# A change to a kernel

A Trainium2 kernel in raw Bass. Each change is traced through the code before it is run; then its result is given, and at the end why.

## The inputs

The reference program's inputs, by name, type and shape:

~~~text
x: float32 [3125, 64]
src: int32 [50000]
dst: int32 [50000]
edge_attr_64: float32 [50000, 64]
edge_type_8: int32 [50000]
edge_weight: float32 [50000]
L0_gnn_W1: float32 [128, 192]
L0_gnn_b1: float32 [128]
L0_gnn_W2: float32 [128, 384]
L0_gnn_b2: float32 [128]
L0_gnn_W3: float32 [64, 384]
L0_gnn_b3: float32 [64]
L1_gnn_W1: float32 [8, 64, 64]
L1_gnn_root1: float32 [64, 64]
L1_gnn_b1: float32 [64]
L1_gnn_W2: float32 [8, 64, 64]
L1_gnn_root2: float32 [64, 64]
L1_gnn_b2: float32 [64]
L2_gnn_W1: float32 [64, 64]
L2_gnn_b1: float32 [64]
L2_gnn_W2: float32 [64, 64]
L2_gnn_b2: float32 [64]
L3_gnn_W1_msg: float32 [128, 64]
L3_gnn_b1_msg: float32 [64]
L3_gnn_W1_app: float32 [128, 64]
L3_gnn_b1_app: float32 [64]
L3_gnn_W2_msg: float32 [128, 64]
L3_gnn_b2_msg: float32 [64]
L3_gnn_W2_app: float32 [128, 64]
L3_gnn_b2_app: float32 [64]
~~~

## The kernel

This version passes the check below. Parts that the changes do not touch are left out, as marked.

~~~python
from contextlib import ExitStack
import concourse.bass as bass
from concourse import mybir
FP32 = mybir.dt.float32
BF16 = mybir.dt.bfloat16
I32 = mybir.dt.int32
ALU = mybir.AluOpType
ACT = mybir.ActivationFunctionType
AX = mybir.AxisListType
P = 128
NODES = 3125
EDGES = 50000
F = 64
HID = 128
# ... lines 15 to 17 left out
NB = -(-NODES // P)
FULLB = NODES // P
LASTN = NODES - FULLB * P
ROWS = NB * P
COLS = EDGES // P
TAIL = EDGES - COLS * P
EC = COLS + 1
SENT = NB * P
GRP = 8
RING = 4
TILES = -(-((EDGES + NB * (P - 1)) // P + 1) // (GRP * RING)) * GRP * RING
ITERS = TILES // (GRP * RING)
GPP = TILES // GRP
# ... lines 31 to 36 left out
assert SSTEPS * 2 * SCOL == COLS
DCOL = 16
DSTEPS = TILES // (2 * DCOL)
assert DSTEPS * 2 * DCOL == TILES
# ... lines 41 to 51 stand in the diff
BANK = 512
NG = 5
GB = NB // NG
assert NG * GB == NB
# ... lines 56 to 60 left out
GATHERS = [n for n, q in enumerate(PASSES) if not q.get("dense")]
DENSE = [n for n, q in enumerate(PASSES) if q.get("dense")]
# ... lines 63 to 68 stand in the diff
    "tag3": dict(k=[HID], d=3 * F, d2=0),
    "rgcn1": dict(k=[F], d=TYPES * F, d2=F),
# ... lines 71 to 83 left out
def gnn_kernel(nc, a, out):
    ctx = ExitStack()
    with ctx:
        def sb(name, shape, dt=FP32):
            return ctx.enter_context(nc.sbuf_tensor(name, shape, dt))
        def sem(name):
            return ctx.enter_context(nc.semaphore(name))
# ... lines 91 to 94 left out
        adj = dram("adj", ((NB + 1) * P, ROWS))
        adj_n = dram("adj_n", ((NB + 1) * P, ROWS))
# ... lines 97 to 99 left out
        iota_f = sb("iota_f", [P, P])
        part_i = sb("part_i", [P, 1], I32)
        part_f = sb("part_f", [P, 1])
        ident = sb("ident", [P, P])
# ... lines 104 to 113 left out
        sel_ring = sb("sel_ring", [P, RING, GRP, P])
        flat_sel = sel_ring[:, :, :, :].rearrange("p s g c -> p (s g c)")
        work = flat_sel[:, 0:9 * TILES].rearrange("p (n c) -> p n c", n=9)
        blk_f, key_f = work[:, 0, :], work[:, 1, :]
# ... lines 118 to 126 stand in the diff
        adj_ring = big[:, :].rearrange("p (j c) -> p j c", j=NCH)
        slot_ring = sb("slot_ring", [P, 2, DCOL], I32)
        tot = sb("tot", [P, NB + 1])
        base = sb("base", [P, NB + 1])
# ... lines 131 to 134 left out
        blk64 = sb("blk64", [1, TILES], I32)
# ... lines 136 to 144 left out
        place_i = sb("place_i", [1, PATCHES], I32)
        row_src = sb("row_src", [P, TILES], I32)
        row_typed = sb("row_typed", [P, TILES], I32)
        loc_dst = sb("loc_dst", [P, TILES])
# ... lines 149 to 160 left out
        p_w, p_blk, p_id, p_iota, p_trash, p_tmp = (
            area[:, o + n * PATCHES:o + (n + 1) * PATCHES] for n in range(6))
        o = NB * TYPES * F
        p_src, p_loc, p_keep = (area[:, o + n * PATCHES:o + (n + 1) * PATCHES] for n in range(3))
        p_iota_i = p_tmp.bitcast(I32)
# ... lines 166 to 172 left out
        xf = nodes("xf", HID)
        agg = nodes("agg", HID)
        h1 = area[:, 0:NB * HID].rearrange("p (b d) -> p b d", b=NB)
        hop = area[:, NB * HID:2 * NB * HID].rearrange("p (b d) -> p b d", b=NB)
        part = area[:, 2 * NB * HID:3 * NB * HID].rearrange("p (b d) -> p b d", b=NB)
# ... lines 178 to 187 stand in the diff
        mean = sb("mean", [P, NB])
# ... lines 189 to 191 left out
        cnt = sb("cnt", [P, NB])
        has = sb("has", [P, NB])
        inv = [sb(f"inv{k}", [P, NB]) for k in range(2)]
# ... lines 195 to 208 left out
        b_msg = [sb(f"b_msg{k}", [P, F]) for k in range(2)]
# ... lines 210 to 216 stand in the diff
        MSG0 = 6 * BANK
        pool_steps = sem("pool_steps")
        sp_steps = sem("sp_steps")
        pe_steps = sem("pe_steps")
# ... lines 221 to 229 left out
        cleared_n = sem("cleared_n")
# ... lines 231 to 236 stand in the diff
        ranked = sem("ranked")
# ... lines 238 to 249 left out
        chosen_read = sem("chosen_read")
# ... lines 251 to 261 stand in the diff
        table_stored = sem("table_stored")
# ... lines 263 to 266 left out
        sel_ready = sem("sel_ready")
        summed = sem("summed")
        acc_done = sem("acc_done")
        acc_saved = sem("acc_saved")
# ... lines 271 to 295 left out
        block = ctx.enter_context(nc.Block())
        @block.sync
        def _(sp):
# ... lines 299 to 353 left out
            def load_chunks(table, c0):
                for c in range(MCH):
                    if c0 + c >= 2:
                        sp.wait_ge(chunk_used, c0 + c - 1)
# ... lines 358 to 368 left out
            sp.wait_ge(scattered[1], D_USED[1])
# ... lines 370 to 388 stand in the diff
                        sp.wait_ge(adj_used, b * NCH + (NB * NCH * n + j + 1))
                        sp.dma_start(adj_ring[:, j, :], matrix[bass.ds(b * P, P), j * CHB * P:(j + 1) * CHB * P])\
                            .then_inc(adj_in[j], 16)
            for n in range(ND):
# ... lines 393 to 400 stand in the diff
                sp.wait_ge(table_made, g + 1)
                staged = wide if PASSES[n].get("typed") else t64[:, :, :]
                sp.dma_start(tables[n].rearrange("(p b) d -> p (b d)", p=P), staged.rearrange("p b d -> p (b d)"))\
                    .then_inc(table_stored, 16)
# ... lines 405 to 412 stand in the diff
                            sp.wait_ge(summed, i * RING + (GPP * g + s + 1))
                            sp.dma_start(attr_ring[:, s, :, :],
                                         edge_table[:, bass.ds(i * (RING * GRP) + s * GRP, GRP), META:REC])\
# ... lines 416 to 421 left out
        def _(pool):
            nc.gpsimd.iota(iota_i[:, :], pattern=[[1, P]], base=0, channel_multiplier=0).then_inc(iota_made, 1)
            nc.gpsimd.iota(part_i[:, :], pattern=[[0, 1]], base=0, channel_multiplier=1).then_inc(iota_made, 1)
            nc.gpsimd.iota(tile0_i[:, :], pattern=[[P, TILES]], base=0, channel_multiplier=0).then_inc(iota_made, 1)
# ... lines 426 to 429 left out
            pool.wait_ge(filled_s, 16 * len(fill_parts(TILES)))
            with pool.Fori(0, SSTEPS) as i:
                for h in range(2):
                    pool.wait_ge(slots_ready, i * 2 + h + 1)
                    pool.wait_ge(attr_in[h], i * 16 + 16)
                    pool.sem_inc(pool_steps, 1)
# ... lines 436 to 443 left out
            with pool.Fori(0, DSTEPS) as i:
                for h in range(2):
                    pool.wait_ge(slots_ready, i * 2 + (2 * SSTEPS + 1 + h + 1))
                    pool.wait_ge(attr_in[h], i * 16 + (a0[h] + 16))
                    pool.sem_inc(pool_steps, 1)
                    for j in range(DCOL):
# ... lines 450 to 457 stand in the diff
                with pool.Fori(0, ITERS) as i:
                    for s in range(RING):
                        pool.wait_ge(idx_ready, i * RING + (g0 + s + 1))
                        pool.sem_inc(pool_steps, 1)
# ... lines 462 to 467 left out
        def _(pe):
# ... lines 469 to 493 left out
            choose([src_t, shift_t, loc_t, w_t])
# ... lines 495 to 513 stand in the diff
                q = PASSES[n]
                banks = -(-NB * (HID if q.get("dense") else F) // BANK)
                for k in range(banks):
                    last = nc.tensor.matmul(ps[:, k * BANK:(k + 1) * BANK], zeros[:, 0:P], zeros[:, :],
# ... lines 518 to 524 stand in the diff
                nc.tensor.matmul(ps[:, 0:1], zeros[:, 0:P], zeros[:, 0:1],
# ... lines 526 to 562 stand in the diff
                if n:
                    pe.wait_ge(acc_saved, n)
                zero_acc(n)
                with pe.Fori(0, NB) as b:
                    for j in range(NCH):
                        pe.wait_ge(adj_in[j], b * 16 + 16 * (NB * m + 1))
                        for k in range(CHB):
                            c = (j * CHB + k) * P
                            last = nc.tensor.matmul(ps[:, c:c + P], adj_ring[:, j, k * P:(k + 1) * P],
                                                    of[:, bass.ds(b, 1), :].rearrange("p a d -> p (a d)"),
                                                    start=False, stop=False, skip_group_check=True)
                        last.then_inc(adj_used, 1)
                close_pass()
            def sum_group(n, i, s):
# ... lines 577 to 585 stand in the diff
                    pe.wait_ge(att_relu, i * RING + (l0 + s + 1))
                else:
                    pe.wait_ge(gathered[s], i * (16 * GRP) + 16 * GRP * (ITERS * GATHERS.index(n) + 1))
                pe.wait_ge(sel_ready, i * RING + (g + s + 1))
# ... lines 590 to 593 left out
                last.then_inc(summed, 1)
            def turn_attr(l, i, s, first=False):
                n = NPASS - 2 + l
                pe.wait_ge(att_loaded[s], i * 16 + 16 * (ITERS * l + 1))
                if not first:
                    pe.wait_ge(att_ready, i * RING + (GPP * l + s))
                pe.sem_inc(pe_steps, 1)
# ... lines 601 to 612 left out
            def run_pass(n):
# ... lines 614 to 632 left out
                else:
                    m = GATHERS.index(n)
# ... lines 635 to 641 stand in the diff
                    steps(ITERS - 1, last=True)
                close_pass()
            def project(name, inputs, weights, bias=None, weights2=None):
# ... lines 645 to 647 left out
                for g in range(NG):
# ... lines 649 to 662 left out
                    for b in range(GB):
                        for c0, w, bi, dd in ((b * pitch, weights, bias, d), (SECOND0 + b * F, weights2, None, F)):
                            if w is None:
                                continue
                            for k, (wk, kd) in enumerate(zip(w, q["k"])):
                                last = nc.tensor.matmul(ps[:, c0:c0 + dd], xT[0:kd, k, b * P:(b + 1) * P], wk,
                                                        start=k == 0, stop=k + 1 == len(w) and bi is None,
                                                        skip_group_check=True)
                            if bi is not None:
                                last = nc.tensor.matmul(ps[:, c0:c0 + dd], ones[0:1, :], bi, start=False, stop=True,
                                                        skip_group_check=True)
# ... lines 674 to 710 left out
        def _(act):
            def make_records(i, h, waited, n=SCOL):
# ... lines 713 to 717 left out
                nc.scalar.copy(slot_ring[:, h, 0:n], slot_i[0][:, c]).then_inc(slots_ready, 1)
# ... lines 719 to 722 left out
            with act.Fori(1, SSTEPS) as i:
                for h in range(2):
# ... lines 725 to 749 stand in the diff
                    for u in range(2 * NCH):
# ... lines 751 to 757 stand in the diff
                    for k, kd in enumerate(q["k"]):
# ... lines 759 to 763 left out
                        nc.scalar.copy(xT[0:kd, k, :], ps[0:kd, TR0:TR0 + GB * P]).then_inc(turned_sb, 1)
# ... lines 765 to 767 left out
            def attr_out(l, i, s, first=False):
                act.wait_ge(att_turned, i * RING + (GPP * l + s + 1))
                if not first:
                    act.wait_ge(att_projected, i * RING + (GPP * l + s))
                nc.scalar.copy(attrT, ps[0:F, ATT0:ATT0 + GRP * P]).then_inc(att_ready, 1)
# ... lines 773 to 807 left out
        def _(dve):
            done = [0]
            def step(ins):
                ins.then_inc(dve_step, 1)
                done[0] += 1
                dve.wait_ge(dve_step, done[0])
            v = nc.vector
            v.memset(src_i[:, COLS:EC], SENT).then_inc(fill_made, 1)
            v.memset(dst_i[:, COLS:EC], SENT).then_inc(fill_made, 1)
            v.memset(typ_i[:, COLS:EC], 0).then_inc(fill_made, 1)
            v.memset(ew[:, COLS:EC], 0.0).then_inc(fill_made, 1)
# ... lines 819 to 830 left out
            step(v.tensor_copy(iota_f[:, :], iota_i[:, :]))
            step(v.tensor_copy(part_f[:, :], part_i[:, :]))
            v.tensor_copy(tile0_f[:, :], tile0_i[:, :])
# ... lines 834 to 840 stand in the diff
                    v.tensor_scalar(eq[:, bass.ds(b, 1), :].rearrange("p a c -> p (a c)"), blk_f[:, 0:n],
                                    iota_f[:, bass.ds(b, 1)], None, ALU.is_equal).then_inc(dve_step, 1)
                    dve.wait_ge(dve_step, b + (done[0] + 1))
                    row = eq[:, bass.ds(b, 1), :].rearrange("p a c -> p (a c)")
                    v.tensor_tensor_scan(cum[:, bass.ds(b, 1), :].rearrange("p a c -> p (a c)"), row, row, 0.0,
                                         ALU.add, ALU.bypass)
                done[0] += NB + 1
                dve.drain()
                v.tensor_copy(tot[:, :], cum[:, :, n - 1]).then_inc(totals_made, 1)
                dve.wait_ge(totals_summed, k + 1)
                step(v.tensor_scalar(padded_i[:, :], ps[:, BANK:BANK + NB + 1], float(P - 1), None, ALU.add))
                step(v.tensor_scalar(padded_i[:, :], padded_i[:, :], 7, 7, ALU.logical_shift_right,
                                     ALU.logical_shift_left))
                step(v.tensor_copy(padded_f[:, :], padded_i[:, :]))
                step(v.tensor_tensor_scan(start[:, :], padded_f[:, :], padded_f[:, :], 0.0, ALU.add, ALU.bypass))
                step(v.tensor_tensor(start[:, :], start[:, :], padded_f[:, :], ALU.subtract))
                step(v.scalar_tensor_tensor(base[:, :], ps[:, 0:NB + 1], -1.0, start[:, :], ALU.add, ALU.add))
                with dve.Fori(0, NB + 1) as b:
                    c = cum[:, bass.ds(b, 1), :].rearrange("p a c -> p (a c)")
                    v.scalar_tensor_tensor(c, c, base[:, bass.ds(b, 1)],
                                           eq[:, bass.ds(b, 1), :].rearrange("p a c -> p (a c)"),
                                           ALU.add, ALU.mult)
                dve.drain()
                step(v.tensor_reduce(blk_f[:, 0:n], cum.rearrange("p b c -> p c b"), AX.X, ALU.add))
                step(v.tensor_copy(slot_i[k][:, :], blk_f[:, 0:n]))
# ... lines 866 to 875 left out
            def rows_of(to):
                v.scalar_tensor_tensor(to, low_i[:, :], float(NB), blk_i[:, :], ALU.mult, ALU.add)
            def place_of(to, ids):
                step(v.tensor_scalar(to, blk_i[:, :], float(NB - 1), float(-P), ALU.min, ALU.mult))
# ... lines 880 to 886 stand in the diff
                v.tensor_copy(key_f[:, c * MT:(c + 1) * MT], chunk[c % 2][:, :, 1]).then_inc(chunk_used, 1)
# ... lines 888 to 894 stand in the diff
            v.engine_nop().then_inc(ranked, 1)
            with dve.Fori(0, DSTEPS) as i:
# ... lines 897 to 917 left out
            def banks(m):
# ... lines 919 to 957 left out
            v.engine_nop().then_inc(chosen_read, 1)
# ... lines 959 to 966 left out
            step(v.scalar_tensor_tensor(p_tmp[r], p_blk[r], float(P), p_tmp[r], ALU.mult, ALU.add))
            step(v.tensor_scalar(p_blk[r, 0:PATCHES - 1], p_keep[r, 1:PATCHES], -1.0, 1.0, ALU.mult, ALU.add))
            step(v.memset(p_blk[r, PATCHES - 1:PATCHES], 1.0))
# ... lines 970 to 1005 stand in the diff
            step(v.tensor_copy(xf[:, :, 0:F], x[:, :, :]))
            v.engine_nop().then_inc(hop_in, 1)
            def prepare(n, i, s):
                q = PASSES[n]
                g = GPP * GATHERS.index(n) + s
# ... lines 1011 to 1020 stand in the diff
                    prepare(n, 0, 0)
                    prepare(n, 0, 1)
                    def steps(i, last=False):
                        for s in range(RING):
# ... lines 1025 to 1027 left out
                            dve.wait_ge(gathered[s], i * (16 * GRP) + 16 * GRP * (ITERS * GATHERS.index(n) + 1))
                            dve.wait_ge(att_projected, i * RING + (GPP * l + s + 1))
# ... lines 1030 to 1032 left out
                    with dve.Fori(0, ITERS - 1) as i:
                        steps(i)
                    steps(ITERS - 1, last=True)
# ... lines 1036 to 1044 stand in the diff
                        for s in range(RING):
                            if not (last and s >= RING - 2):
                                ni, ns = (i, s + 2) if s + 2 < RING else (i + 1, s + 2 - RING)
# ... lines 1048 to 1058 stand in the diff
                dve.wait_ge(acc_done, n + 1)
            def sums(n):
                return ps[:, 0:NB * F].rearrange("p (b d) -> p b d", d=F)
            def dense_sums(c=0, d=F):
                return ps[:, 0:NB * HID].rearrange("p (b d) -> p b d", d=HID)[:, :, c:c + d]
            def drain_products(name, post):
# ... lines 1065 to 1067 left out
                for g in range(NG):
                    dve.wait_ge(product, q["index"] * NG + g + 1)
                    b = slice(g * GB, (g + 1) * GB)
                    first = ps[:, 0:GB * pitch].rearrange("p (b d) -> p b d", d=pitch)[:, :, 0:d]
                    second = ps[:, SECOND0:SECOND0 + GB * F].rearrange("p (b d) -> p b d", d=F)
                    post(b, first, second).then_inc(product_out, 1)
            def wide_of(t, n=F):
                return t.unsqueeze(2).to_broadcast([P, NB, n])
# ... lines 1076 to 1085 left out
            def signal(s):
                v.engine_nop().then_inc(s, 1)
# ... lines 1088 to 1099 left out
            def hyper(b, first, second):
                return v.tensor_copy(agg[:, b, 0:F], first[:, :, 0:F])
            def message(k):
                def post(b, first, second):
# ... lines 1104 to 1111 stand in the diff
                step(v.tensor_tensor(inv[k][:, :], inv[k][:, :], has[:, :], ALU.mult))
            v.engine_nop().then_inc(att_added, 1)
            def saved(n):
                dve.wait_ge(acc_saved, n)
            dve.wait_ge(acc_done, 1)
            v.tensor_copy(xf[:, :, F:HID], dense_sums()).then_inc(acc_saved, 1)
            saved(1)
            signal(hop_in)
            dve.wait_ge(acc_done, 2)
            v.tensor_copy(agg[:, :, 0:F], dense_sums(F)).then_inc(acc_saved, 1)
# ... lines 1122 to 1126 left out
            dve.wait_ge(acc_done, 3)
            v.tensor_copy(hop, dense_sums(0, HID)).then_inc(acc_saved, 1)
# ... lines 1129 to 1157 left out
            v.tensor_tensor(h64[:, :, :], sums(6), r64[:, :, :], ALU.add).then_inc(acc_saved, 1)
            dve.wait_ge(acc_saved, 7)
# ... lines 1160 to 1164 left out
            v.tensor_tensor(h64[:, :, :], sums(7), r64[:, :, :], ALU.add).then_inc(acc_saved, 1)
            dve.wait_ge(acc_saved, 8)
# ... lines 1167 to 1170 left out
            v.memset(agg[:, :, F + 1:HID], 0.0)
            drain_products("hyper1", hyper)
            dve.wait_ge(product_out, 6 * NG)
# ... lines 1174 to 1188 stand in the diff
                step(v.tensor_tensor(h64[:, :, :], h64[:, :, :], bias, ALU.add))
                if k == 0:
# ... lines 1191 to 1206 left out
            v.tensor_copy(agg[:, :, 0:F], sums(12)).then_inc(acc_saved, 1)
# ... lines 1208 to 1253 left out
~~~

## The check

Each version is built for the chip and then run in the instruction-level simulator with its race detector on. The run must end, and the outputs must be finite and agree with the reference within bounds. A version can fail by a data race, a semaphore race, a deadlock, NaN or inf, wrong values, a read of memory that it has not written, or a refusal by the build. The simulator fills memory that was never written with NaN and refuses most reads of bytes that still belong to an earlier tile.

## Change 1, to the kernel above

~~~diff
--- before.py
+++ after.py
@@ -41,11 +41,14 @@
 MCH = 8
 MT = TILES // MCH
 PST = 10
-PATCHES = -(-(TILES + NB * (NB - 1)) // PST) * PST
+PATCHES = -(-(TILES + NB * (NB - 1)) // (2 * PST)) * 2 * PST
 PSTEPS = PATCHES // PST
+PIN = 2 * PST
+POUT = [2 * PST, PST]
 PBANKS = 5
 CBANKS = 2
-assert PSTEPS <= 2 * GPP and PSTEPS - GPP == GPP - 2
+CSETS = [GPP, PSTEPS - GPP]
+assert CSETS[0] % 2 == CSETS[1] % 2 == 0 and CSETS[1] == GPP - 2
 PH = PATCHES // 2
 TK = 4
 TQ = TILES // TK
@@ -63,6 +66,7 @@
 ND = 6
 CHB = 5
 NCH = NB // CHB
+TB = 5
 PROJ = {
     "tag1": dict(k=[HID, F], d=HID, d2=0),
     "tag2": dict(k=[HID, HID, HID], d=HID, d2=0),
@@ -118,9 +122,6 @@
         blk_i, low_i = work[:, 2, :].bitcast(I32), work[:, 3, :].bitcast(I32)
         src_s, dst_s, w_s, typ_s, bsrc_real = (work[:, k, :] for k in range(4, 9))
         blk2_f = work[:, 1, :]
-        to_ring = flat_sel[:, 0:PST * P].rearrange("p (j c) -> p j c", j=PST)
-        from_ring = flat_sel[:, PST * P:2 * PST * P].rearrange("p (j c) -> p j c", j=PST)
-        patch_ring = flat_sel[:, 2 * PST * P:3 * PST * P].rearrange("p (j c) -> p j c", j=PST)
         big = sb("big", [P, NCH * CHB * P])
         msg_ring = big[:, 0:RING * GRP * F].rearrange("p (s c) -> p s c", s=RING)
         rec_ring = big[:, 0:2 * DCOL * REC].rearrange("p (h c r) -> p h c r", h=2, c=DCOL)
@@ -178,10 +179,14 @@
         t64 = nodes("t64", F)
         r64 = nodes("r64", F)
         h64 = nodes("h64", F)
+        def slots_of(t, n):
+            return t[:, 0:n * P].rearrange("p (j c) -> p j c", j=n)
         flat_agg = agg[:, :, :].rearrange("p b d -> p (b d)")
-        cto_ring = flat_agg[:, 0:PST * P].rearrange("p (j c) -> p j c", j=PST)
-        cfrom_ring = flat_agg[:, PST * P:2 * PST * P].rearrange("p (j c) -> p j c", j=PST)
-        cpatch_ring = xf[:, :, :].rearrange("p b d -> p (b d)")[:, 0:PST * P].rearrange("p (j c) -> p j c", j=PST)
+        flat_xf = xf[:, :, :].rearrange("p b d -> p (b d)")
+        flat_t64 = t64[:, :, :].rearrange("p b d -> p (b d)")
+        to_rings = [slots_of(big[:, :], PIN), slots_of(flat_agg, PIN)]
+        from_rings = [slots_of(flat_sel, PIN), slots_of(flat_xf, PIN)]
+        patch_rings = [slots_of(flat_agg, POUT[0]), slots_of(flat_t64, POUT[1])]
         SUB = [range(0, 3), range(3, CHB)]
         turned_ring = area[:, 0:2 * 3 * P].rearrange("p (u c) -> p u c", u=2)
         xT = sb("xT", [P, 3, GB * P])
@@ -210,7 +215,6 @@
         b_app = [sb(f"b_app{k}", [P, F]) for k in range(2)]
         b_hyp = [sb(f"b_hyp{k}", [P, F]) for k in range(2)]
         ps = ctx.enter_context(nc.psum_tensor("ps", [P, 8 * BANK], FP32))
-        CNT0 = 4 * BANK
         TR0 = 5 * BANK
         SECOND0 = 7 * BANK
         ATT0 = 4 * BANK
@@ -231,6 +235,8 @@
         ct_turned = sem("ct_turned")
         ct_ready = sem("ct_ready")
         ct_used = sem("ct_used")
+        row_summed = sem("row_summed")
+        row_saved = sem("row_saved")
         dve_step = sem("dve_step")
         totals_made = sem("totals_made")
         totals_summed = sem("totals_summed")
@@ -251,11 +257,12 @@
         patches_ready = sem("patches_ready")
         to_near = sem("to_near")
         to_ready = sem("to_ready")
+        from_made = sem("from_made")
         from_ready = sem("from_ready")
         patch_made = sem("patch_made")
         patch_summed = sem("patch_summed")
         ring_cleared = sem("ring_cleared")
-        patch_stored = [sem(f"patch_stored{j}") for j in range(PST)]
+        patch_stored = [[sem(f"patch_stored{k}_{j}") for j in range(POUT[k])] for k in range(2)]
         adj_in = [sem(f"adj_in{j}") for j in range(NCH)]
         adj_used = sem("adj_used")
         hop_in = sem("hop_in")
@@ -370,19 +377,23 @@
             load_chunks(edge_table, MCH)
             sp.wait_ge(patches_ready, 1)
             sp.wait_ge(cleared, 16 * 4 * SSTEPS)
-            def store_patches(matrix, ring, i, g0):
+            def store_patches(k, matrix, i, c0):
                 _, at = nc.values_load_multi_w_load_instructions(
-                    place_i[0:1, bass.ds(i * PST + g0 % PSTEPS * PST, PST)], engines=[mybir.EngineType.SP], min_val=0,
-                    max_val=NB * P * ROWS + PST * P, skip_runtime_bounds_check_because="made from block numbers")
+                    place_i[0:1, bass.ds(i * (2 * PST) + c0, PST)], engines=[mybir.EngineType.SP], min_val=0,
+                    max_val=NB * P * ROWS + 2 * PST * P, skip_runtime_bounds_check_because="made from block numbers")
                 for j in range(PST):
-                    sp.wait_ge(patch_summed, i * PST + (g0 * PST + j + 1))
+                    slot = (c0 + j) % POUT[k]
+                    sp.wait_ge(patch_summed, i * (2 * PST) + (k * PATCHES + c0 + j + 1))
                     sp.sem_inc(sp_steps, 1)
                     sp.dma_start(bass.AP(tensor=matrix.tensor, offset=at[j], ap=[[ROWS, P], [1, P]]),
-                                 ring[:, j, :]).then_inc(patch_stored[j], 16)
-            with sp.Fori(0, PSTEPS) as i:
-                store_patches(adj, patch_ring, i, 0)
-            for j in range(PST):
-                sp.wait_ge(patch_stored[j], 16 * PSTEPS)
+                                 patch_rings[k][:, slot, :]).then_inc(patch_stored[k][slot], 16)
+            def all_stored(k):
+                for stored in patch_stored[k]:
+                    sp.wait_ge(stored, 16 * (PATCHES // POUT[k]))
+            with sp.Fori(0, PSTEPS // 2) as i:
+                for h in range(2):
+                    store_patches(0, adj, i, h * PST)
+            all_stored(0)
             def load_matrix(n, matrix):
                 with sp.Fori(0, NB) as b:
                     for j in range(NCH):
@@ -393,8 +404,7 @@
                 load_matrix(n, adj)
             for g, n in enumerate(GATHERS):
                 if g == 2:
-                    for j in range(PST):
-                        sp.wait_ge(patch_stored[j], 2 * 16 * PSTEPS)
+                    all_stored(1)
                     sp.wait_ge(acc_done, GATHERS[1] + 1)
                     for k in range(ND, len(DENSE)):
                         load_matrix(k, adj_n)
@@ -405,8 +415,9 @@
                 if PASSES[n].get("typed"):
                     if g == 0:
                         sp.wait_ge(cleared_n, 16 * 4 * DSTEPS)
-                    with sp.Fori(0, GPP if g == 0 else PSTEPS - GPP) as i:
-                        store_patches(adj_n, cpatch_ring, i, PSTEPS + GPP * g)
+                    with sp.Fori(0, CSETS[g] // 2) as i:
+                        for h in range(2):
+                            store_patches(1, adj_n, i, (g * CSETS[0] + h) * PST)
                 if PASSES[n].get("attr"):
                     with sp.Fori(0, ITERS) as i:
                         for s in range(RING):
@@ -450,8 +461,15 @@
                         put(records_d, h, j)
             nc.gpsimd.iota(p_iota_i, pattern=[[1, PATCHES]], base=0, channel_multiplier=0).then_inc(iota_made, 1)
             pool.wait_ge(iota_made, 5)
-            nc.gpsimd.iota(p_iota_i, pattern=[[0, PSTEPS], [P, PST]], base=NB * P * ROWS, channel_multiplier=0)\
+            nc.gpsimd.iota(p_iota_i, pattern=[[0, PSTEPS // 2], [P, 2 * PST]], base=NB * P * ROWS, channel_multiplier=0)\
                 .then_inc(iota_made, 1)
+            pool.wait_ge(patches_ready, 1)
+            with pool.Fori(0, PSTEPS // 2) as i:
+                for h in range(2):
+                    t = from_rings[0][:, h * PST:(h + 1) * PST, :]
+                    pool.wait_ge(from_made, i * 2 + h + 1)
+                    nc.gpsimd.tensor_tensor(t, t, p_w[:, bass.ds(i * (2 * PST) + h * PST, PST)].unsqueeze(2)
+                                            .to_broadcast([P, PST, P]), ALU.mult).then_inc(from_ready, 1)
             for g, n in enumerate(GATHERS):
                 pool.wait_ge(table_stored, 16 * (g + 1))
                 g0 = GPP * g
@@ -495,19 +513,21 @@
             pe.wait_ge(chosen_read, 1)
             choose([tile_t, None])
             pe.wait_ge(patches_ready, 1)
-            def patches(to, fr, i, g0, bank0, banks, first=False):
+            def patches(k, i, w, c0, bank0, banks, first=False):
+                pe.wait_ge(to_ready, i * (w // PST) + (k * PSTEPS + c0 // PST + 1))
+                pe.wait_ge(from_ready, i * (w // PST) + (k * PSTEPS + c0 // PST + 1))
                 for j in range(PST):
-                    n = g0 * PST + j + 1
-                    pe.wait_ge(to_ready, i * PST + n)
-                    pe.wait_ge(from_ready, i * PST + n)
                     if not (first and j < banks):
-                        pe.wait_ge(patch_summed, i * PST + (n - banks))
-                    c = (bank0 + j % banks) * BANK
-                    nc.tensor.matmul(ps[:, c:c + P], to[:, j, :], fr[:, j, :], start=True, stop=True,
-                                     skip_group_check=True).then_inc(patch_made, 1)
-            patches(to_ring, from_ring, 0, 0, 0, PBANKS, first=True)
-            with pe.Fori(1, PSTEPS) as i:
-                patches(to_ring, from_ring, i, 0, 0, PBANKS)
+                        pe.wait_ge(patch_summed, i * w + (k * PATCHES + c0 + j + 1 - banks))
+                    b0 = (bank0 + j % banks) * BANK
+                    slot = (c0 + j) % PIN
+                    nc.tensor.matmul(ps[:, b0:b0 + P], to_rings[k][:, slot, :], from_rings[k][:, slot, :],
+                                     start=True, stop=True, skip_group_check=True).then_inc(patch_made, 1)
+            patches(0, 0, 2 * PST, 0, 0, PBANKS, first=True)
+            patches(0, 0, 2 * PST, PST, 0, PBANKS)
+            with pe.Fori(1, PSTEPS // 2) as i:
+                for h in range(2):
+                    patches(0, i, 2 * PST, h * PST, 0, PBANKS)
             pe.wait_ge(patch_summed, PATCHES)
             pe.wait_ge(weights_in, 16 * N_WEIGHTS)
             def zero_acc(n):
@@ -518,7 +538,7 @@
                                             start=True, stop=False, skip_group_check=True)
                 last.then_inc(acc_zeroed, 1)
                 if n == 0:
-                    for free, m in ((summed, RING), (adj_used, NCH), (ct_used, 2)):
+                    for free, m in ((summed, RING), (adj_used, NCH), (ct_used, 2), (ct_ready, 2)):
                         nc.tensor.matmul(ps[:, 0:1], zeros[:, 0:P], zeros[:, 0:1],
                                          start=False, stop=False, skip_group_check=True).then_inc(free, m)
             def close_pass():
@@ -526,37 +546,43 @@
                                  start=False, stop=False, skip_group_check=True).then_inc(acc_done, 1)
             def turned_pass(n, of):
                 m = DENSE.index(n)
-                t0 = 2 * NCH * NB * ((m - ND) // 2)
+                r0 = NB * ((m - ND) // 2)
                 pe.wait_ge(hop_in, m + 1)
                 pe.wait_ge(acc_saved, n)
-                zero_acc(n)
-                with pe.Fori(0, NB) as b:
-                    for u in range(2 * NCH + 1):
-                        if u < 2 * NCH:
-                            j, sub = u // 2, SUB[u % 2]
-                            if u % 2 == 0:
-                                pe.wait_ge(adj_in[j], b * 16 + 16 * (NB * m + 1))
-                            if not (t0 == 0 and u == 0):
-                                pe.wait_ge(ct_ready, b * (2 * NCH) + (t0 + u))
-                            else:
-                                pe.wait_ge(ct_ready, b * (2 * NCH))
-                            pe.sem_inc(pe_steps, 1)
-                            for q, k in enumerate(sub):
-                                last = nc.tensor.transpose(ps[:, 7 * BANK + q * P:7 * BANK + (q + 1) * P],
-                                                           adj_ring[:, j, k * P:(k + 1) * P], ident[:, :])
-                            last.then_inc(ct_turned, 1)
-                        if u:
-                            j, sub = (u - 1) // 2, SUB[(u - 1) % 2]
-                            pe.wait_ge(ct_ready, b * (2 * NCH) + (t0 + u))
-                            for q, k in enumerate(sub):
-                                last = nc.tensor.matmul(ps[:, bass.ds(b * P, P)],
-                                                        turned_ring[:, (u - 1) % 2, q * P:(q + 1) * P],
-                                                        of[:, j * CHB + k, :],
-                                                        start=False, stop=False, skip_group_check=True)
-                            last.then_inc(ct_used, 1)
-                            if (u - 1) % 2:
-                                pe.sem_inc(adj_used, 1)
-                close_pass()
+                def turn(i, k, u):
+                    j, sub = u // 2, SUB[u % 2]
+                    before = (r0 + k) * 2 * NCH + u
+                    if u % 2 == 0:
+                        pe.wait_ge(adj_in[j], i * (16 * TB) + 16 * (NB * m + k + 1))
+                    pe.wait_ge(ct_ready, i * (TB * 2 * NCH) + (before + 1))
+                    pe.sem_inc(pe_steps, 1)
+                    for q, c in enumerate(sub):
+                        last = nc.tensor.transpose(ps[:, (TB + u % 2) * BANK + q * P:(TB + u % 2) * BANK + (q + 1) * P],
+                                                   adj_ring[:, j, c * P:(c + 1) * P], ident[:, :])
+                    last.then_inc(ct_turned, 1)
+                def multiply(i, k, u):
+                    j, sub = u // 2, SUB[u % 2]
+                    if u == 0:
+                        pe.wait_ge(row_saved, i * TB + (r0 + k + 1))
+                    pe.wait_ge(ct_ready, i * (TB * 2 * NCH) + ((r0 + k) * 2 * NCH + u + 3))
+                    for q, c in enumerate(sub):
+                        last = nc.tensor.matmul(ps[:, k * BANK:k * BANK + P], turned_ring[:, u % 2, q * P:(q + 1) * P],
+                                                of[:, j * CHB + c, :], start=u == 0 and q == 0,
+                                                stop=u + 1 == 2 * NCH and q + 1 == len(sub), skip_group_check=True)
+                    last.then_inc(ct_used, 1)
+                    if u % 2:
+                        pe.sem_inc(adj_used, 1)
+                    if u + 1 == 2 * NCH:
+                        pe.sem_inc(row_summed, 1)
+                with pe.Fori(0, NB // TB) as i:
+                    turn(i, 0, 0)
+                    for k in range(TB):
+                        for u in range(2 * NCH):
+                            nk, nu = (k, u + 1) if u + 1 < 2 * NCH else (k + 1, 0)
+                            if nk < TB:
+                                turn(i, nk, nu)
+                            multiply(i, k, u)
+                pe.sem_inc(acc_done, 1)
             def dense_pass(n, of):
                 m = DENSE.index(n)
                 pe.wait_ge(hop_in, m + 1)
@@ -577,9 +603,8 @@
                 q = PASSES[n]
                 d = F
                 g = GPP * GATHERS.index(n)
-                offsets = blk64
                 _, at = nc.values_load_multi_w_load_instructions(
-                    offsets[0:1, bass.ds(i * (RING * GRP) + s * GRP, GRP)], engines=[mybir.EngineType.PE],
+                    blk64[0:1, bass.ds(i * (RING * GRP) + s * GRP, GRP)], engines=[mybir.EngineType.PE],
                     min_val=0, max_val=(NB - 1) * d, skip_runtime_bounds_check_because="blocks are 0..24")
                 if q.get("attr"):
                     l0 = GPP * (n - (NPASS - 2))
@@ -635,7 +660,7 @@
                     def steps(i, last=False):
                         for s in range(RING):
                             if not (last and m == 1 and s >= RING - 2):
-                                patches(cto_ring, cfrom_ring, i * RING, PSTEPS + GPP * m + s, 4, CBANKS)
+                                patches(1, i, RING * PST, (GPP * m + s) * PST, 4, CBANKS)
                             sum_group(n, i, s)
                     with pe.Fori(0, ITERS - 1) as i:
                         steps(i)
@@ -725,25 +750,25 @@
                     make_records(i, h, i * (16 * SCOL))
             make_records(SSTEPS, 0, 16 * SCOL * SSTEPS, n=1)
             act.wait_ge(patches_ready, 1)
-            def select_to(to, i, g0, first=False):
-                half = PST // 2
+            def select_to(k, i, w, c0, first=False):
+                h = c0 // PST % 2
+                if not first:
+                    act.wait_ge(patch_made, i * w + (k * PATCHES + c0 - PST))
+                for j in range(PST):
+                    nc.scalar.activation(to_rings[k][:, h * PST + j, :], iota_f[:, :], ACT.Abs,
+                                         bias=p_loc[:, bass.ds(i * w + (c0 + j), 1)]).then_inc(to_near, 1)
+                act.wait_ge(to_near, i * w + (k * PATCHES + c0 + PST))
+                t = to_rings[k][:, h * PST:(h + 1) * PST, :]
+                nc.scalar.activation(t, t, ACT.Relu, bias=1.0, scale=-1.0).then_inc(to_ready, 1)
+            for h in range(2):
+                select_to(0, 0, 2 * PST, h * PST, first=True)
+            with act.Fori(1, PSTEPS // 2) as i:
                 for h in range(2):
-                    for j in range(h * half, (h + 1) * half):
-                        if not first:
-                            act.wait_ge(patch_made, i * PST + (g0 * PST + j + 1 - PST))
-                        nc.scalar.activation(to[:, j, :], iota_f[:, :], ACT.Abs,
-                                             bias=p_loc[:, bass.ds(i * PST + (g0 % PSTEPS * PST + j), 1)])\
-                            .then_inc(to_near, 1)
-                    for j in range(h * half, (h + 1) * half):
-                        act.wait_ge(to_near, i * PST + (g0 * PST + j + 1))
-                        nc.scalar.activation(to[:, j, :], to[:, j, :], ACT.Relu, bias=1.0, scale=-1.0)\
-                            .then_inc(to_ready, 1)
-            select_to(to_ring, 0, 0, first=True)
-            with act.Fori(1, PSTEPS) as i:
-                select_to(to_ring, i, 0)
+                    select_to(0, i, 2 * PST, h * PST)
             def count_pass(m):
-                with act.Fori(0, GPP if m == 0 else PSTEPS - GPP) as i:
-                    select_to(cto_ring, i, PSTEPS + GPP * m)
+                with act.Fori(0, CSETS[m] // 2) as i:
+                    for h in range(2):
+                        select_to(1, i, 2 * PST, (m * CSETS[0] + h) * PST)
             def turned_out(m):
                 t0 = 2 * NCH * NB * m
                 with act.Fori(0, NB) as b:
@@ -751,7 +776,7 @@
                         act.wait_ge(ct_turned, b * (2 * NCH) + (t0 + u + 1))
                         act.wait_ge(ct_used, b * (2 * NCH) + (t0 + u + 1))
                         n = len(SUB[u % 2]) * P
-                        nc.scalar.copy(turned_ring[:, u % 2, 0:n], ps[:, 7 * BANK:7 * BANK + n]).then_inc(ct_ready, 1)
+                        nc.scalar.copy(turned_ring[:, u % 2, 0:n], ps[:, (TB + u % 2) * BANK:(TB + u % 2) * BANK + n]).then_inc(ct_ready, 1)
             def turn_out(name):
                 q = PROJ[name]
                 for g in range(NG):
@@ -834,7 +859,7 @@
             v.tensor_scalar(ident[:, :], iota_f[:, :], part_f[:, 0:1], None, ALU.is_equal)
             v.tensor_scalar(below[:, :], iota_f[:, :], part_f[:, 0:1], None, ALU.is_gt).then_inc(consts_made, 1)
             dve.wait_ge(edges_in, 16 * N_EDGE_LOADS)
-            def rank(k, n, b0):
+            def rank(k, n):
                 eq = eq_all[:, 0:(NB + 1) * n].rearrange("p (b c) -> p b c", c=n)
                 cum = cum_all[:, 0:(NB + 1) * n].rearrange("p (b c) -> p b c", c=n)
                 with dve.Fori(0, NB + 1) as b:
@@ -880,7 +905,7 @@
                 step(v.tensor_tensor(to, ids, to, ALU.add))
             split_ids(src_i[:, :], EC)
             step(v.tensor_copy(blk_f[:, 0:EC], blk_i[:, 0:EC]))
-            rank(0, EC, 0)
+            rank(0, EC)
             v.engine_nop().then_inc(ranked, 1)
             for c in range(MCH):
                 dve.wait_ge(chunk_in[c % 2], 16 * (c // 2 + 1))
@@ -888,7 +913,7 @@
             dve.wait_ge(chunk_used, MCH)
             split_ids(key_f)
             step(v.tensor_copy(blk_f, blk_i))
-            rank(1, TILES, 0)
+            rank(1, TILES)
             v.tensor_scalar(low_i, slot_i[1][:, :], P - 1, None, ALU.bitwise_and)
             step(v.tensor_scalar(blk_i, slot_i[1][:, :], 7, None, ALU.logical_shift_right))
             step(v.scalar_tensor_tensor(slot_i[1][:, :], low_i, float(TILES_D), blk_i, ALU.mult, ALU.add))
@@ -970,36 +995,38 @@
             step(v.scalar_tensor_tensor(p_blk[r], p_id[r], 0.0, p_blk[r], ALU.is_lt, ALU.mult))
             step(v.tensor_tensor(p_tmp[r], p_tmp[r], p_blk[r], ALU.mult))
             step(v.tensor_tensor(place_i[:, :], p_tmp[r], p_trash[r], ALU.add))
-            step(v.memset(patch_ring, 0.0))
+            step(v.memset(patch_rings[0], 0.0))
             v.engine_nop().then_inc(patches_ready, 1)
-            def select_from(to, i, j, g0, weighted=True):
-                c = bass.ds(i * PST + (g0 % PSTEPS * PST + j), 1)
-                if weighted:
-                    last = v.tensor_scalar(to[:, j, :], iota_f[:, :], p_src[:, c], p_w[:, c], ALU.is_equal, ALU.mult)
-                else:
-                    last = v.tensor_scalar(to[:, j, :], iota_f[:, :], p_src[:, c], None, ALU.is_equal)
-                last.then_inc(from_ready, 1)
-            def join_patch(ring, i, j, g0, bank, first=False):
-                n = g0 * PST + j
-                dve.wait_ge(patch_made, i * PST + (n + 1))
-                if not first:
-                    dve.wait_ge(patch_stored[j], i * 16 + 16 * g0)
-                if not (first and j == 0):
-                    dve.wait_ge(patch_summed, i * PST + n)
-                v.scalar_tensor_tensor(ring[:, j, :], ring[:, (j - 1) % PST, :],
-                                       p_keep[:, bass.ds(i * PST + (g0 % PSTEPS * PST + j), 1)],
-                                       ps[:, bank * BANK:bank * BANK + P], ALU.mult, ALU.add).then_inc(patch_summed, 1)
-            for j in range(PST):
-                select_from(from_ring, 0, j, 0)
-            for j in range(PST):
-                join_patch(patch_ring, 0, j, 0, j % PBANKS, first=True)
-                select_from(from_ring, 1, j, 0)
-            with dve.Fori(1, PSTEPS - 1) as i:
+            iota_set = iota_f[:, :].unsqueeze(1).to_broadcast([P, PST, P])
+            def select_from(k, i, w, c0):
+                h = c0 // PST % 2
+                places = p_src[:, bass.ds(i * w + c0, PST)].unsqueeze(2).to_broadcast([P, PST, P])
+                v.tensor_tensor(from_rings[k][:, h * PST:(h + 1) * PST, :], iota_set, places, ALU.is_equal)\
+                    .then_inc(from_made if k == 0 else from_ready, 1)
+            def join_patches(k, i, w, c0, bank0, banks, first=False):
                 for j in range(PST):
-                    join_patch(patch_ring, i, j, 0, j % PBANKS)
-                    select_from(from_ring, i, j, 1)
-            for j in range(PST):
-                join_patch(patch_ring, PSTEPS - 1, j, 0, j % PBANKS)
+                    n = k * PATCHES + c0 + j
+                    slot = (c0 + j) % POUT[k]
+                    dve.wait_ge(patch_made, i * w + (n + 1))
+                    if not first:
+                        dve.wait_ge(patch_stored[k][slot], i * (16 * w // POUT[k]) + 16 * ((c0 + j) // POUT[k]))
+                    if not (first and n == 0):
+                        dve.wait_ge(patch_summed, i * w + n)
+                    b0 = (bank0 + j % banks) * BANK
+                    v.scalar_tensor_tensor(patch_rings[k][:, slot, :], patch_rings[k][:, (slot - 1) % POUT[k], :],
+                                           p_keep[:, bass.ds(i * w + (c0 + j), 1)], ps[:, b0:b0 + P],
+                                           ALU.mult, ALU.add).then_inc(patch_summed, 1)
+            for h in range(2):
+                select_from(0, 0, 2 * PST, h * PST)
+            for h in range(2):
+                join_patches(0, 0, 2 * PST, h * PST, 0, PBANKS, first=True)
+                select_from(0, 1, 2 * PST, h * PST)
+            with dve.Fori(1, PSTEPS // 2 - 1) as i:
+                for h in range(2):
+                    join_patches(0, i, 2 * PST, h * PST, 0, PBANKS)
+                    select_from(0, i, 2 * PST, (h + 2) * PST)
+            for h in range(2):
+                join_patches(0, PSTEPS // 2 - 1, 2 * PST, h * PST, 0, PBANKS)
             dve.wait_ge(patch_summed, PATCHES)
             dve.wait_ge(x_in, 32)
             step(v.memset(xf[:, :, F:HID], 0.0))
@@ -1011,10 +1038,9 @@
                 c0 = i * (RING * GRP) + s * GRP
                 dve.wait_ge(summed, i * RING + (g + 1))
                 v.tensor_copy(idx_ring[:, s, :], index_of(q)[:, bass.ds(c0, GRP)]).then_inc(idx_ready, 1)
-                for j in range(GRP):
-                    c = bass.ds(c0 + j, 1)
-                    last = v.tensor_scalar(sel_ring[:, s, j, :], iota_f[:, :], loc_dst[:, c], None, ALU.is_equal)
-                last.then_inc(sel_ready, 1)
+                places = loc_dst[:, bass.ds(c0, GRP)].unsqueeze(2).to_broadcast([P, GRP, P])
+                v.tensor_tensor(sel_ring[:, s, :, :], iota_f[:, :].unsqueeze(1).to_broadcast([P, GRP, P]), places,
+                                ALU.is_equal).then_inc(sel_ready, 1)
             def run_pass(n):
                 if PASSES[n].get("attr"):
                     l = n - (NPASS - 2)
@@ -1036,9 +1062,10 @@
                 else:
                     m = GATHERS.index(n)
                     if m == 0:
-                        step(v.memset(cpatch_ring, 0.0))
-                        for j in range(PST):
-                            select_from(cfrom_ring, 0, j, PSTEPS, weighted=False)
+                        dve.wait_ge(cleared_n, 16 * 4 * DSTEPS)
+                        step(v.memset(patch_rings[1], 0.0))
+                        for h in range(2):
+                            select_from(1, 0, 2 * PST, h * PST)
                     prepare(n, 0, 0)
                     prepare(n, 0, 1)
                     def steps(i, last=False):
@@ -1048,11 +1075,10 @@
                                 prepare(n, ni, ns)
                             if last and m == 1 and s >= RING - 2:
                                 continue
-                            g0 = PSTEPS + GPP * m + s
-                            for j in range(PST):
-                                join_patch(cpatch_ring, i * RING, j, g0, 4 + j % CBANKS)
-                                if not (last and m == 1 and s == RING - 3):
-                                    select_from(cfrom_ring, i * RING, j, g0 + 1, weighted=False)
+                            c0 = (GPP * m + s) * PST
+                            join_patches(1, i, RING * PST, c0, 4, CBANKS)
+                            if not (last and m == 1):
+                                select_from(1, i, RING * PST, c0 + 2 * PST)
                     with dve.Fori(0, ITERS - 1) as i:
                         steps(i)
                     steps(ITERS - 1, last=True)
@@ -1104,8 +1130,8 @@
                     v.tensor_tensor(t64[:, b, :], first[:, :, 0:F], along(b_msg[k]), ALU.add)
                     return v.tensor_tensor(r64[:, b, :], first[:, :, F:HID], along(b_app[k]), ALU.add)
                 return post
-            def inverse_degree(k):
-                step(v.tensor_copy(cnt[:, :], dense_sums(F, 1).rearrange("p b d -> p (b d)")))
+            def inverse_degree(k, counts):
+                step(v.tensor_copy(cnt[:, :], counts))
                 v.tensor_scalar(has[:, :], cnt[:, :], 1.0, None, ALU.min)
                 step(v.tensor_scalar(inv[k][:, :], cnt[:, :], 1.0, None, ALU.max))
                 step(v.reciprocal(inv[k][:, :], inv[k][:, :]))
@@ -1174,15 +1200,23 @@
             signal(hop_in)
             for k in range(2):
                 n = 8 + 2 * k
+                if k == 0:
+                    v.engine_nop().then_inc(row_saved, TB)
+                with dve.Fori(0, NB // TB) as i:
+                    for b in range(TB):
+                        dve.wait_ge(row_summed, i * TB + (NB * k + b + 1))
+                        v.tensor_copy(xf[:, bass.ds(i * TB + b, 1), :].rearrange("p a d -> p (a d)"),
+                                      ps[:, b * BANK:b * BANK + P]).then_inc(row_saved, 1)
+                dve.wait_ge(row_saved, TB + NB * (k + 1))
+                if k == 0:
+                    inverse_degree(0, xf[:, :, F])
                 dve.wait_ge(acc_done, n + 1)
-                if k == 0:
-                    inverse_degree(0)
-                v.tensor_tensor(agg[:, :, 0:F], dense_sums(), wide_of(inv[0][:, :]), ALU.mult).then_inc(acc_saved, 1)
+                v.tensor_tensor(agg[:, :, 0:F], xf[:, :, 0:F], wide_of(inv[0][:, :]), ALU.mult).then_inc(acc_saved, 1)
                 saved(n + 1)
                 signal(hop_in)
                 dve.wait_ge(acc_done, n + 2)
                 if k == 0:
-                    inverse_degree(1)
+                    inverse_degree(1, dense_sums(F, 1).rearrange("p b d -> p (b d)"))
                 v.tensor_tensor(h64[:, :, :], dense_sums(), wide_of(inv[1][:, :]), ALU.mult).then_inc(acc_saved, 1)
                 saved(n + 2)
                 bias = b_hyp[k][:, :].unsqueeze(1).to_broadcast([P, NB, F])
~~~

### Trace

1. Hunks in order.
- Constants: PATCHES rounded to 20, PIN, POUT, CSETS, TB.
- Rings move: to_rings = big, agg; from_rings = flat_sel, xf; patch_rings = agg, t64.
- CNT0 dropped. New semaphores row_summed, row_saved, from_made; patch_stored becomes 20+10.
- SP: store_patches by slot, all_stored, loops of two sets.
- Pool: trash iota of period 20; new multiply of from_rings[0] by p_w.
- PE: patches waits per set; ct_ready preloaded with 2; turned_pass rewritten with banks 0-4 for rows and 5/6 for transposes, without zero_acc and close_pass; blk64 inlined; k=1 call.
- ACT: select_to per set; turned_out reads bank 5+u%2.
- DVE: rank loses an argument; select_from and join_patches per set; prepare as one tensor_tensor; cleared_n wait; inverse_degree takes counts; rows copied from PSUM into xf.

2. Numbers. NB=25, TILES=416, ITERS=13, GPP=52. PATCHES: 1016 rounds to 1020, PSTEPS=102, CSETS=[52,50]; the assert holds. PIN needs 2560 columns: big, agg and xf have 3200, flat_sel 4096. POUT[1] needs 1280 of t64's 1600. No new SBUF tensor; 23 more semaphores.

3. k=0 producers. Set S=2i+h uses half h. ACT waits `patch_made >= i*w + c0 - PST` = 10(S-1), so set S-2 has been multiplied: S=2 gives 10, S=101 gives 1000. Relu waits to_near 10(S+1). DVE select_from runs 2+2+49·2 = 102 times; its last column start is 49·20+30 = 1010. Each rewrite of a half follows join j=9 of that half, which waited on patch_made for the whole set. Pool waits `from_made, i*2+h+1`, 102 times, with SBUF operands only and after patches_ready, so p_w is written. PE waits S+1 on to_ready and from_ready. The counts meet.

4. Joins and stores. For k=0 the patch_stored wait is 16i, because (c0+j)//20 = 0: trip i needs i stores of that slot. The first join reads slot 19, zeroed by the stepped memset. For k=1 the wait is 64i+16(52m+s), the set number times 16. all_stored gives 16·51 and 16·102. Do two trash stores overlap unordered? The trash column has period 20, so equal columns share a slot, and store → patch_stored → join → patch_summed → store chains them. The largest trash column, 19·128+128 = 2560, is below ROWS = 3200.

5. Aliases. adj loads into big start after all_stored(0), which lies behind every patch matmul that reads to_rings[0]. The write of agg after `acc_done, 2` also lies behind all_stored(0). t64 is zeroed after cleared_n. Which buffer feeds the clearing DMAs, and whether t64 or xf is written between passes 6 and 7, is in lines left out.

6. k=1 counts. select_from covers sets 0 and 1 in the prologue, sets 2..53 in m=0, and sets 54..101 in m=1 (i=11, s=3 gives 52+3+2+44 = 101). from_ready reaches 204. PE waits 4i+102+52m+s+1, at most 204 (i=12, m=1, s=1). DVE's first increment follows `patch_made` 1020, hence Pool's 102nd. ACT covers sets 52m+2i+h with the parity of PE's slot (c0+j)%20. This part agrees.

7. Transposes in turned_pass. Let g be the running index, (r0+5i+k)·10+u, with r0 = 0 for m=6 and 25 for m=8. ct_ready = 2 + copies.
- turn waits g+1: copy g-2, of the same bank, is done.
- multiply waits g+3: copy g is done.
- ACT waits ct_turned g+1 and ct_used g+1 (preload 2): multiply g-2 is done.
- g=0: turn(0) needs 1, turn(1) needs 2, multiply(0) needs 3 after the first copy. g=499 needs 502 = 2+500.
While ACT reads bank 5, PE transposes into bank 6 and multiplies in banks 0-4. adj_in is 16(25m+5i+k+1), matching load_matrix. No cycle and no bank clash.

8. `pe.sem_inc(adj_used, 1)`. It frees adj_ring chunk j, which only the transposes read. Those completed before ct_turned, the ACT copy and the `ct_ready` wait at the head of multiply(u). That wait closes it.

9. row_saved. The preload is 5. Row R waits R+1, so R-4 copies are done, which includes row R-5 in the same bank. R=0 needs 1; R=49 needs 50 (45 copies). `start=u == 0 and q == 0` opens each row's group in its own bank, so zero_acc is not needed for values. DVE's final wait is 5+25(k+1).

10. row_summed. The last multiply of a row (u=9) issues two matmuls into `ps[:, k*BANK:k*BANK+P]`, then `last.then_inc(ct_used, 1)`, `pe.sem_inc(adj_used, 1)` and `pe.sem_inc(row_summed, 1)`. DVE does `dve.wait_ge(row_summed, i*TB + (NB*k+b+1))` and copies `ps[:, b*BANK:b*BANK+P]`. Is that read ordered after the matmuls complete?
- The increment is not attached to a matmul, and PE neither waits on ct_used nor drains before it.
- The Trainium skill, "PSUM — Partial Sum Buffer", states that an increment made by the sequencer after a matmul waits only for dispatch and can fire while the matmul is in flight; the increment belongs on the producing instruction or on a drain.
- DVE waits on nothing else in that loop. The completion signal ct_used goes to ACT only.
- The removed `close_pass()` carried acc_done on a matmul, and that was the ordering for this read.
At i=0, b=0 of pass 8 the DVE read of bank 0 is unordered with the last TensorE writes to bank 0. The same holds for all 50 rows: a read-after-write race in one PSUM bank.

11. `pe.sem_inc(acc_done, 1)` is the same kind of increment. DVE then overwrites `agg[:, :, 0:F]`, the `of` operand of the final matmuls, and its only other path, row_saved, hangs on row_summed. This second unordered pair comes after the one in step 10.

12. Removed zero_acc in passes 8 and 10 drops two acc_zeroed increments. Any waiter on acc_zeroed would be in lines left out, so no finding rests on it.

13. Remaining DVE changes. prepare writes [128,8,128] from two broadcast SBUF inputs starting at partition 0, with one sel_ready per group as before. `inverse_degree(0, xf[:, :, F])` reads after the row_saved wait, when all 128 columns of the 25 rows are written. The operands are legal.

14. Weighing. The patch pipeline, the transposes and all printed counts close. The missing completion edge in step 10 is present on every schedule and is met at the first row of pass 8, ahead of step 11 and of any effect from step 12. The forecast is a data race between the row's last matmul and DVE's copy out of PSUM bank 0.

Verdict before the run: it fails with a data race (chance of passing: 17 in 100).

### Result

The version failed with a data race.

~~~text
PsumBankConflict: PSUM bank conflict (core 0): DVE READ(ps) and the earlier PE WRITE(ps) both use PSUM bank 0, partitions 0-31, and nothing orders them: the earlier instruction is PE instruction #7390 and engine DVE is only synchronized with PE instructions through #7382.
Prior Instruction I-5256 :  PE Matmult out=[dt.float32@ps_set:[[4096, 128], [1, 128]]] in=[dt.float32@agg_set+3072:[[3200, 128], [1, 128]], dt.float32@area_set+512:[[16500, 128], [1, 128]]] start_tensor_calc=False stop_tensor_calc=True tile_size=(128, 128) tile_position=(0, 0)  update:S[ct_used]++1
Current Instruction I-11731 : DVE TensorCopy out=[dt.float32@xf_set:R[DVE_tmp_11736][[3200, 128], [1, 128]]] in=[dt.float32@ps_set:[[4096, 128], [1, 128]]]  update:S[row_saved]++1
~~~

## Trying a fix

Steps 10 and 11 found this: the prior Matmult increments ct_used, while DVE's TensorCopy hangs on the sequencer's row_summed increment. The repair supplies matmul completion before row_summed and acc_done. A PE wait on ct_used, 2 preloaded plus one per multiply, orders both at one place.

~~~diff
--- before.py
+++ after.py
@@ -574,4 +574,5 @@
                         pe.sem_inc(adj_used, 1)
                     if u + 1 == 2 * NCH:
+                        pe.wait_ge(ct_used, i * (TB * 2 * NCH) + ((r0 + k + 1) * 2 * NCH + 2))
                         pe.sem_inc(row_summed, 1)
                 with pe.Fori(0, NB // TB) as i:
~~~

After row 0 ct_used stands at 12, and after row 49 at 502; the new wait asks exactly these counts and depends only on multiplies already issued, so it adds no cycle. row_summed then follows the row's last matmul, and acc_done follows the last row's wait. The main remaining risk is step 12: a left-out wait on acc_zeroed may likely still expect increments from passes 8 and 10. The later passes have not yet been checked. Chance of passing: 72 in 100.

The patched version passed the check.

The run confirms that the added `ct_used` wait clears the reported conflict and that no later fault fails the check; the patched version was not run on a chip. It cures the fault and covers `acc_done` as well. It gives up an overlap: PE holds its next transposes and multiplies until each row's last matmul completes. The forecast's guess about left-out `acc_zeroed` waits did not come true.

## Why change 1 failed

The deciding rule is in the Trainium skill, "PSUM — Partial Sum Buffer": an increment by the sequencer after a matmul waits only for dispatch, not completion, so by itself it is not a completion signal. Before the change, `close_pass()` gave one through `acc_done`.

A chip could meet this fault too: the page gives a PSUM collision error and wrong reads for two engines in one bank and quadrant at the same time (not run).

The trace in hindsight. Step 10 decided it: it named the unattached `row_summed` increment, the bank 0 copy and the unused `ct_used` signal.

Step 11's second unordered pair follows from the code of the failing version, though the message reports only the first. The patched version keeps `pe.sem_inc(acc_done, 1)` but does not have that fault, because PE waits for the last row's final matmuls before it raises `acc_done`.

Steps 5 and 12 rested on left-out lines and said so. The patched version leaves the ring aliases and the dropped `zero_acc` calls unchanged, so neither doubt fails the check. Step 8's closure of `adj_used` holds there as well.

To carry over. When a change hands a PSUM result to another engine through a new semaphore, check that the increment rides on the last matmul via `then_inc`. A standalone `pe.sem_inc` is safe only where an earlier wait or a drain already proves the guarded accesses complete.
